# A change to a kernel

A Trainium2 kernel in raw Bass. Each change is traced through the code before it is run; then its result is given, and at the end why.

## The inputs

From the reference program:

~~~python
kernel_name = 'mk_gnn_resnorm_d4_gnn_r32_2a44a5'
~~~

The reference program's inputs, by name, type and shape:

~~~text
x: float32 [3125, 128]
src: int32 [53125]
dst: int32 [53125]
edge_type_8: int32 [53125]
L0_gnn_message_W: float32 [8, 128, 128]
L0_gnn_message_b: float32 [8, 128]
L0_gnn_gru_w_ih: float32 [384, 128]
L0_gnn_gru_w_hh: float32 [384, 128]
L0_gnn_gru_b_ih: float32 [384]
L0_gnn_gru_b_hh: float32 [384]
L1_gnn_W1: float32 [128, 128]
L1_gnn_b1: float32 [128]
L1_gnn_W2: float32 [128, 128]
L1_gnn_b2: float32 [128]
L1_gnn_c1_Wl: float32 [128, 128]
L1_gnn_c1_bl: float32 [128]
L1_gnn_c1_Wr: float32 [128, 128]
L1_gnn_c2_Wl: float32 [128, 128]
L1_gnn_c2_bl: float32 [128]
L1_gnn_c2_Wr: float32 [128, 128]
L2_gnn_weight: float32 [8, 128, 128]
L2_gnn_self_loop_weight: float32 [128, 128]
L2_gnn_bias: float32 [128]
L3_gnn_W: float32 [128, 128]
L3_gnn_att: float32 [4, 64]
L3_gnn_bias: float32 [128]
~~~

## The kernel

This version passes the check below. Parts that the changes do not touch are left out, as marked.

~~~python
import concourse.bass as bass
from concourse import mybir
from concourse.alu_op_type import AluOpType as ALU
from contextlib import ExitStack
F32 = mybir.dt.float32
BF16 = mybir.dt.bfloat16
I32 = mybir.dt.int32
ACT = mybir.ActivationFunctionType
AX = mybir.AxisListType
ds = bass.ds
P = 128
NODES, EDGES, FEAT, TYPES = 3125, 53125, 128, 8
HEADS, HEAD_F = 4, 32
TILES = -(-NODES // P)
PADN = TILES * P
FULL = NODES // P
LASTN = NODES - FULL * P
HALVES = 2
UNIT = HALVES * P
PADE = -(-EDGES // UNIT) * UNIT
PER = PADE // P
LASTP = EDGES - (P - 1) * PER
P_BITS, TYPE_BITS = P.bit_length() - 1, TYPES.bit_length() - 1
SLOTS = 8
GROUP = 5
GROUPS = TILES // GROUP
GW = GROUP * P
AW = 132
TROW = FEAT + HEADS + 6
FAR = 2.0 ** 100
EPS = 1e-5
LAG_TURN, LAG_MASK, LAG_MAX, LAG_SPREAD, LAG_LOGIT, LAG_EXP, LAG_WEIGHT, LAG_SUM, LAG_ADD = 1, 2, 3, 4, 4, 5, 5, 6, 7
LAG_LAST = 7
LEAD = 2
class Cut:
    def __init__(self, halves, uj, skew):
        self.halves, self.edges, self.skew = halves, halves * P, skew
        self.bits = self.edges.bit_length() - 1
        self.rows = PADE // self.edges
        self.units = self.rows + TILES - 1
        self.turns = self.units // SLOTS
        self.uj, self.uq = uj, self.units // uj
        assert self.uq * uj == self.units and self.uq <= P and self.turns * SLOTS == self.units
CHUNKS = Cut(1, 4, 0)
PAIRS = Cut(HALVES, 2, LAG_MAX)
assert GROUPS * GROUP == TILES and 0 < LASTP <= PER
class Unit:
    def __init__(self, cut, turn, at):
        self.cut = cut
        self.n = turn * SLOTS + at
        self.at = at
        self.slot = at % SLOTS
        self.round = turn + at // SLOTS
    def count(self, more=0, k=0):
        return self.n + (1 + more + k * CHUNKS.units)
    def gathered(self, k):
        return self.round * (16 * self.cut.halves) + (self.cut.halves + k * CHUNKS.turns) * 16
    def within(self):
        return not isinstance(self.n, int) or 0 <= self.n < self.cut.units
    def loads(self):
        return not isinstance(self.n, int) or -self.cut.skew <= self.n < self.cut.units
    def after(self, n):
        return not isinstance(self.n, int) or self.n >= n
def over_units(eng, cut, step, lag):
    for b in range(SLOTS):
        step(lambda delay: Unit(cut, 0, b - delay))
    with eng.Fori(1, cut.turns) as turn:
        for b in range(SLOTS):
            step(lambda delay: Unit(cut, turn, b - delay))
    for b in range(lag):
        step(lambda delay: Unit(cut, cut.turns, b - delay))
def build(nc, x, src, dst, etype, L0W, L0b, w_ih, w_hh, b_ih, b_hh, W1, b1, W2, b2, c1l, c1b, c1r,
          c2l, c2b, c2r, L2W, L2S, L2b, L3W, L3a, L3b, out):
    with ExitStack() as ctx:
        def sb(name, shape, dt=F32):
            return ctx.enter_context(nc.sbuf_tensor(name, shape, dt))
        def sem(name):
            return ctx.enter_context(nc.semaphore(name))
        typed_table = nc.dram_tensor("typed_table", (PADN * TYPES, FEAT), F32, kind="Internal").ap()
        node_table = nc.dram_tensor("node_table", (PADN, FEAT), F32, kind="Internal").ap()
        gat_table = nc.dram_tensor("gat_table", (PADN, TROW), F32, kind="Internal").ap()
        list_code = nc.dram_tensor("list_code", (PADE, 1), I32, kind="Internal").ap()
        list_dst = nc.dram_tensor("list_dst", (PADE, 1), I32, kind="Internal").ap()
        unit_tiles = {cut: nc.dram_tensor(f"unit_tiles{cut.halves}", (cut.units, 1), I32, kind="Internal").ap() for cut in (CHUNKS, PAIRS)}
        PS = ctx.enter_context(nc.psum_tensor("PS", [P, 8 * 512], F32))
# ... lines 86 to 133 left out
        def of_cut(name, shape, dt=F32):
            return {cut: sb(f"{name}{cut.halves}", shape(cut), dt) for cut in (CHUNKS, PAIRS)}
        pr = of_cut("pr", lambda c: [c.uq, 3, c.uj])
        prc = of_cut("prc", lambda c: [c.uq, c.uj, TILES])
# ... lines 138 to 146 left out
        tile_at = of_cut("tile_at", lambda c: [1, c.units + 4], I32)
        ix = sb("ix", [P, SLOTS, HALVES], I32)
        g = sb("g", [P, SLOTS, HALVES, TROW])
        oh = sb("oh", [P, SLOTS, HALVES, P])
        ohm = sb("ohm", [P, SLOTS, HALVES, P], BF16)
        ohT = sb("ohT", [P, SLOTS, HALVES, P], BF16)
        aT = sb("aT", [12, SLOTS, HALVES, P], BF16)
        cm = sb("cm", [P, SLOTS, 12])
        lg = sb("lg", [P, SLOTS, 3, HALVES, HEADS])
        bm = sb("bm", [P, SLOTS, 8])
        bmp = sb("bmp", [P, SLOTS, 3, 8], BF16)
        bmr = sb("bmr", [P, SLOTS, 8])
        zero8 = sb("zero8", [P, 8])
        fs = sb("fs", [P, SLOTS, HALVES, 8])
        state = sb("state", [P, TILES + 1, 8])
        wd = sb("wd", [P, SLOTS, HALVES, HEADS])
        dm = sb("dm", [P, SLOTS, HEADS])
        rescale = sb("rescale", [P, SLOTS, HEADS])
        wm = sb("wm", [P, SLOTS, HALVES, HEADS, HEAD_F + 1])
        stats = sb("stats", [P, GROUP, 6])
        mv = sb("mv", [P, GROUP, 2])
# ... lines 168 to 214 left out
        split_ready = sem("split_ready")
        spread, logits, weights, weighted = sem("spread"), sem("logits"), sem("weights"), sem("weighted")
        out_rows, out_written = sem("out_rows"), sem("out_written")
        block = ctx.enter_context(nc.Block())
# ... lines 219 to 221 left out
        def region(r, width=GW):
            return PS[:, 1024 * r:1024 * r + width]
        def bank(b, n=512, p=P):
            return PS[0:p, 512 * b:512 * b + n]
        def acc_cols(tile, n):
            return acc[:, ds(tile * AW, n)]
        @block.sync
        def _(sp):
# ... lines 230 to 239 left out
            def typed(k):
                with sp.Fori(0, GROUPS) as i:
                    for j in range(GROUP):
                        sp.wait_ge(typed_evac[k], i * (2 * GROUP) + 2 * j + 2)
                        sp.dma_start(typed_table[ds(i * (GW * TYPES) + j * P * TYPES, P * TYPES), :].rearrange("(p t) d -> p (t d)", t=TYPES),
                                     typed_out[:, j, :]).then_inc(typed_written[k][j], 16)
            def plain(k):
                with sp.Fori(0, GROUPS) as i:
                    sp.wait_ge(rows_ready[k], i + 1)
                    sp.dma_start(node_table[ds(i * GW, GW), :].rearrange("(j p) d -> p j d", p=P),
                                 rows[:, ds(i * GW, GW)].rearrange("p (j d) -> p j d", d=FEAT)).then_inc(table_written[k + 1], 16)
# ... lines 251 to 267 left out
        def _(pool):
            steps = [0]
            def link(ins):
                steps[0] += 1
                ins.then_inc(pool_seq, 1)
                pool.wait_ge(pool_seq, steps[0])
# ... lines 274 to 307 left out
            with pool.If(disorder > 0):
                pool.wait_ge(place_ready, 1)
                with pool.Fori(0, PER) as t:
                    pool.tensor_copy(scat[:, 0:1], e_pos[:, ds(t, 1)])
                    pool.tensor_copy(scat[:, 1:2], e_code[:, ds(t, 1)])
                    pool.tensor_copy(scat[:, 2:3], e_dst[:, ds(t, 1)]).then_inc(place_ready, 1)
                    pool.wait_ge(place_ready, t + 2)
                    pool.sem_inc(pace, 1)
                    pool.indirect_dma_start(list_code, bass.IndirectOffsetOnAxis(ap=scat[:, 0:1], axis=0),
                                            scat[:, 1:2], None).then_inc(scattered, 16)
                    pool.indirect_dma_start(list_dst, bass.IndirectOffsetOnAxis(ap=scat[:, 0:1], axis=0),
                                            scat[:, 2:3], None).then_inc(scattered, 16)
                    pool.wait_ge(scattered, t * 32 + 32)
                    pool.sem_inc(pace, 1)
            with pool.Else():
                pool.dma_start(list_code.rearrange("(p t) a -> p (t a)", t=PER), e_code[:, :]).then_inc(scattered, 16)
                pool.dma_start(list_dst.rearrange("(p t) a -> p (t a)", t=PER), e_dst[:, :]).then_inc(scattered, 16)
                pool.wait_ge(scattered, 32)
                pool.sem_inc(pace, 1)
            for at, cut in enumerate((CHUNKS, PAIRS)):
                pool.wait_ge(units_ready, at + 1)
                pool.sem_inc(pace, 1)
                code_rows = list_code.rearrange("(r e) a -> r (e a)", e=cut.edges)
                dst_rows = list_dst.rearrange("(r e) a -> r (e a)", e=cut.edges)
                for j in range(cut.uj):
                    where = bass.IndirectOffsetOnAxis(ap=unit_row[cut][:, j:j + 1], axis=0)
                    pool.indirect_dma_start(got_i[cut][:, j, :], None, code_rows, where).then_inc(rows_got[cut], 16)
                    pool.indirect_dma_start(got_i[cut][:, cut.uj + j, :], None, dst_rows, where).then_inc(rows_got[cut], 16)
                pool.dma_start(unit_tiles[cut].rearrange("(j p) a -> p (j a)", p=cut.uq), unit_tile[cut][:, :],
                               allow_slow_non_contiguous=True).then_inc(unit_dma, 16)
            pool.wait_ge(unit_dma, 32)
            for cut in (CHUNKS, PAIRS):
                pool.dma_start(tile_at[cut][:, cut.skew:cut.skew + cut.units], unit_tiles[cut].rearrange("n a -> a n")).then_inc(tiles_loaded, 16)
            split_step = sem("split_step")
            def split(u):
                if not u.within():
                    return
                whole, left = bm[:, u.slot, :], bmr[:, u.slot, :]
                part = [bmp[:, u.slot, n, :] for n in range(3)]
                pool.wait_ge(seg_max, u.count())
                pool.tensor_tensor(part[0], whole, zero8[:, :], ALU.add).then_inc(split_step, 1)
                pool.wait_ge(split_step, u.n * 3 + 1)
                pool.tensor_tensor(left, whole, part[0], ALU.subtract).then_inc(split_step, 1)
                pool.wait_ge(split_step, u.n * 3 + 2)
                pool.tensor_tensor(part[1], left, zero8[:, :], ALU.add).then_inc(split_step, 1)
                pool.wait_ge(split_step, u.n * 3 + 3)
                pool.tensor_tensor(part[2], left, part[1], ALU.subtract).then_inc(split_ready, 1)
            def gathers(k, cut, table, width, written, total):
                for s in written:
                    pool.wait_ge(s, total)
                def gather(u):
                    pool.wait_ge(ix_ready, u.count(0, k))
                    pool.sem_inc(pace, 1)
                    for half in range(cut.halves):
                        pool.indirect_dma_start(g[:, u.slot, half, 0:width], None, table,
                                                bass.IndirectOffsetOnAxis(ap=ix[:, u.slot, half:half + 1], axis=0))\
                            .then_inc(arrived[u.slot], 16)
                def beat(at):
                    u = at(0)
                    if u.within():
                        gather(u)
                    if k == 4:
                        split(at(LEAD + LAG_MAX))
                over_units(pool, cut, beat, LEAD + LAG_MAX if k == 4 else 0)
            gathers(0, CHUNKS, typed_table, FEAT, typed_written[0], 16 * GROUPS)
            gathers(1, CHUNKS, node_table, FEAT, [table_written[1]], 16 * GROUPS)
            gathers(2, CHUNKS, node_table, FEAT, [table_written[2]], 16 * GROUPS)
            gathers(3, CHUNKS, typed_table, FEAT, typed_written[1], 16 * GROUPS)
            gathers(4, PAIRS, gat_table, TROW, [table_written[4]], 16)
        @block.scalar
        def _(act):
            for n, w in ((W1i, W1), (W2i, W2), (C1L, c1l), (C1R, c1r), (C2L, c2l), (C2R, c2r), (L3i, L3W)):
                act.dma_start(wraw[:, n, :], w).then_inc(loaded_w, 16)
            for n, w in ((IH, w_ih), (HH, w_hh)):
                act.dma_start(wraw[:, n:n + 3, :], w.rearrange("(k p) d -> p k d", p=P)).then_inc(loaded_w, 16)
            act.dma_start(L0W_sb[:, :, :], L0W.rearrange("t h d -> h t d")).then_inc(loaded_w, 16)
            act.dma_start(L2W_sb[:, :, :], L2W.rearrange("t h d -> h t d")).then_inc(loaded_w, 16)
            act.dma_start(selfw[:, :], L2S).then_inc(loaded_w, 16)
            act.dma_start(L0b_raw[:, 0, :], L0b.rearrange("t d -> (t d)").partition_broadcast(96)).then_inc(loaded_w, 16)
            act.dma_start(L3b_bc[:, :], L3b.partition_broadcast(P)).then_inc(loaded_w, 16)
            for n, b in ((B_IH, b_ih), (B_HH, b_hh)):
                act.dma_start(bcol[:, n:n + 3], b.rearrange("(k p) -> p k", p=P), allow_slow_non_contiguous=True).then_inc(loaded_w, 16)
            for n, b in ((B1, b1), (B2, b2), (B_C1, c1b), (B_C2, c2b), (B_L2, L2b)):
                act.dma_start(bcol[:, n:n + 1], b.rearrange("(p a) -> p a", a=1), allow_slow_non_contiguous=True).then_inc(loaded_w, 16)
            act.wait_ge(att_zeroed, 1)
            for h in range(HEADS):
                for side in range(2):
                    act.dma_start(att[h * HEAD_F:(h + 1) * HEAD_F, side * HEADS + h:side * HEADS + h + 1],
                                  L3a[h, side * HEAD_F:(side + 1) * HEAD_F].rearrange("(p a) -> p a", a=1), allow_slow_non_contiguous=True).then_inc(loaded_w, 16)
            act.wait_ge(weights_turned, 1)
            act.activation(wT[:, :, :].rearrange("p k d -> p (k d)"), PS[:, 0:12 * FEAT], ACT.Copy).then_inc(weights_ready, 1)
            act.activation(w3a[:, :], bank(4, FEAT + 2 * HEADS), ACT.Copy).then_inc(weights_ready, 1)
            with act.Fori(0, GROUPS) as i:
                act.wait_ge(x_turned, i + 1)
                act.activation(xT[:, ds(i * GW, GW)], region(1), ACT.Copy).then_inc(xT_ready, 1)
            def typed(k):
                def unit(i, j, half, first):
                    u = 2 * j + half
                    act.wait_ge(typed_done[k], i * (2 * GROUP) + u + 1)
                    if not first and half == 0:
                        act.wait_ge(typed_written[k][j], i * 16)
                    act.activation(typed_out[:, j, 512 * half:512 * half + 512], bank(u % 5), ACT.Copy).then_inc(typed_evac[k], 1)
                for j in range(GROUP):
                    for half in range(2):
                        unit(0, j, half, True)
                with act.Fori(1, GROUPS) as i:
                    for j in range(GROUP):
                        for half in range(2):
                            unit(i, j, half, False)
            typed(0)
            for at, (cut, codes) in enumerate(((CHUNKS, unit_code), (PAIRS, unit_src[PAIRS]))):
# ... lines 419 to 422 left out
            def columns(k, cols):
                def beat(u):
                    u = u(0)
                    if u.after(SLOTS):
                        act.wait_ge(product, u.count(-SLOTS, k))
                    act.activation(ix[:, u.slot, 0:1], cols[:, 0, ds(u.n, 1)], ACT.Copy).then_inc(ix_ready, 1)
                over_units(act, CHUNKS, beat, 0)
            def norm(k, i):
                act.wait_ge(var_ready[k], i + 1)
                act.activation(sd[:, :], mv[:, :, 1], ACT.Sqrt, bias=epst[:, 0:1]).then_inc(std_ready[k], 1)
# ... lines 433 to 458 left out
            def sage1(i, first=False, last=False):
                if not last:
                    act.wait_ge(agg_turned[1], i + 1)
                    act.activation(mT[:, :], region(0), ACT.Copy).then_inc(agg_T[1], 1)
                if not first:
                    act.wait_ge(linear2_done[1], i)
                    act.activation(hT[:, ds(i * GW - GW, GW)], region(2), ACT.Relu, bias=bcol[:, B2:B2 + 1]).then_inc(hidden2_T[1], 1)
                if not last:
                    act.wait_ge(linear_done[1], i + 1)
                    act.activation(cT[:, :], region(1), ACT.Relu, bias=bcol[:, B_C1:B_C1 + 1]).then_inc(hidden_T[1], 1)
# ... lines 469 to 473 left out
            def sage2(i, first=False, last=False):
                if not last:
                    act.wait_ge(agg_turned[2], i + 1)
                    act.activation(mT[:, :], region(0), ACT.Copy).then_inc(agg_T[2], 1)
                if not first:
                    norm(2, i - 1)
                if not last:
                    act.wait_ge(linear_done[2], i + 1)
                    act.activation(cT[:, :], region(1), ACT.Relu, bias=bcol[:, B_C2:B_C2 + 1]).then_inc(hidden_T[2], 1)
                if not first:
                    act.wait_ge(x_again[2], i)
                    act.activation(xT[:, ds(i * GW - GW, GW)], region(3), ACT.Copy).then_inc(x_T[2], 1)
# ... lines 486 to 491 left out
            def relational(i, first=False, last=False):
                if not last:
                    act.wait_ge(linear_done[3], i + 1)
                    act.activation(cT[:, :], region(0), ACT.Relu, bias=bcol[:, B_L2:B_L2 + 1]).then_inc(hidden_T[3], 1)
                if not first:
                    norm(3, i - 1)
                    act.wait_ge(x_again[3], i)
                    act.activation(xT[:, ds(i * GW - GW, GW)], region(2), ACT.Copy).then_inc(x_T[3], 1)
# ... lines 500 to 502 left out
            relational(GROUPS, last=True)
            def beat(at):
                w = at(LEAD + LAG_EXP)
                if w.within():
                    act.wait_ge(logits, w.count())
                    act.activation(rescale[:, w.slot, :], dm[:, w.slot, :], ACT.Exp)
                    act.activation(wm[:, w.slot, :, :, HEAD_F], wd[:, w.slot, :, :], ACT.Exp).then_inc(weights, 1)
                u = at(0)
                if u.within():
                    if u.after(SLOTS):
                        act.wait_ge(weighted, u.count(-SLOTS))
                    act.activation(ix[:, u.slot, :], unit_src[PAIRS][:, :, ds(u.n, 1)].rearrange("p a b -> p (a b)"), ACT.Copy).then_inc(ix_ready, 1)
                o = at(LEAD)
                if o.within():
                    act.wait_ge(oh_ready, o.count(0, 4))
                    act.activation(oh[:, o.slot, :, :], ohm[:, o.slot, :, :], ACT.Copy, bias=1.0).then_inc(oh_float, 1)
                t = at(LEAD + LAG_TURN)
                if t.within():
                    act.wait_ge(turned, t.count())
                    act.activation(ohT[:, t.slot, :, :].rearrange("p a e -> p (a e)"), bank(0, UNIT), ACT.Identity, bias=onesf[:, 0:1])
                    act.activation(aT[:, t.slot, :, :].rearrange("p a e -> p (a e)"), PS[0:12, UNIT:2 * UNIT], ACT.Copy).then_inc(turned_sb, 1)
            over_units(act, PAIRS, beat, LEAD + LAG_LAST)
            with act.Fori(0, GROUPS) as i:
                norm(4, i)
        @block.tensor
        def _(pe):
            def turn_group(r, source, i):
                for j in range(GROUP):
                    last = pe.transpose(PS[:, 1024 * r + j * P:1024 * r + (j + 1) * P],
                                        source(i, j), identf[:, :])
                return last
            def linear(r, parts):
                for c0, n in ((0, 512), (512, GW - 512)):
                    for q, (w, feats) in enumerate(parts):
                        last = pe.matmul(PS[:, 1024 * r + c0:1024 * r + c0 + n], w, feats(c0, n),
                                         start=(q == 0), stop=(q == len(parts) - 1))
                return last
            def whole(tile):
                return lambda c0, n: tile[:, c0:c0 + n]
            def of(tile, i):
                return lambda c0, n: tile[:, ds(i * GW + c0, n)]
            def node_tile(i, j):
                return xn[:, ds(i * GW + j * P, P)]
            pe.wait_ge(const_ready, 1)
            pe.wait_ge(loaded_w, 16 * 29)
# ... lines 548 to 556 left out
            def buckets():
                pe.wait_ge(rowtot_ready, 1)
                pe.matmul(bank(6, TILES + 1), onesf[:, :], rowtot[:, :], start=True, stop=True).then_inc(bucket_sums, 1)
                pe.matmul(bank(7, TILES + 1), below[:, :], rowtot[:, :], start=True, stop=True).then_inc(bucket_base, 1)
                pe.wait_ge(bad_ready, 1)
                pe.matmul(bank(5, 1), onesf[:, :], bad[:, 0:1], start=True, stop=True).then_inc(bad_sum, 1)
            def typed(k, w):
                def unit(i, j, half, first):
                    u = 2 * j + half
                    if not (first and u < 5):
                        pe.wait_ge(typed_evac[k], i * (2 * GROUP) + u - 4)
                    last = pe.matmul(bank(u % 5), xT[:, ds(i * GW + j * P, P)],
                                     w[:, 4 * half:4 * half + 4, :].rearrange("p t d -> p (t d)"), start=True, stop=(k == 1))
                    if k == 0:
                        last = pe.matmul(bank(u % 5), onesb[:, :], L0b_parts[:, 512 * half:512 * half + 512], start=False, stop=True)
                    last.then_inc(typed_done[k], 1)
# ... lines 573 to 592 left out
            def sums(k, width):
                def beat(u):
                    u = u(0)
                    pe.wait_ge(oh_ready, u.count(0, k))
                    if u.after(4):
                        pe.wait_ge(acc_done, u.count(-4, k))
                    pe.wait_ge(arrived[u.slot], u.gathered(k))
                    pe.matmul(bank(u.slot % 4, width), oh[:, u.slot, 0, :], g[:, u.slot, 0, 0:width],
                              start=True, stop=True).then_inc(product, 1)
                over_units(pe, CHUNKS, beat, 0)
            sums(0, FEAT + 1)
            pe.wait_ge(acc_done, 1 * CHUNKS.units)
# ... lines 605 to 669 left out
            for i in range(GROUPS + 1):
# ... lines 671 to 679 left out
                if i > 0:
# ... lines 681 to 685 left out
                    WA = FEAT + 2 * HEADS
                    for j in range(GROUP):
                        at = 3072 + (j * WA if j < 3 else 512 + (j - 3) * WA)
                        last = pe.matmul(PS[:, at:at + WA], xT[:, ds(i * GW - GW + j * P, P)], w3a[:, :], start=True, stop=True)
                    last.then_inc(rows_turned_back[3], 1)
            pe.wait_ge(rows_ready[3], GROUPS)
            def beat(at):
                f = at(LAG_SPREAD)
                if f.within():
                    pe.wait_ge(split_ready, f.count())
                    if f.after(1):
                        pe.wait_ge(logits, f.count(-1))
                    for half in range(HALVES):
                        last = pe.matmul(PS[:, 2560 + 24 * half:2584 + 24 * half], ohT[:, f.slot, half, :],
                                         bmp[:, f.slot, :, :].rearrange("p k c -> p (k c)"), start=True, stop=True)
                    last.then_inc(spread, 1)
                s = at(LAG_SUM)
                if s.within():
                    pe.wait_ge(oh_float, s.count())
                    pe.wait_ge(weighted, s.count())
                    if s.after(2):
                        pe.wait_ge(acc_done, s.count(-2, 4))
                    for half in range(HALVES):
                        last = pe.matmul(bank(6 + s.slot % 2, AW), oh[:, s.slot, half, :], wm[:, s.slot, half, :, :].rearrange("p h f -> p (h f)"),
                                         start=(half == 0), stop=(half == HALVES - 1))
                    last.then_inc(product, 1)
                m = at(LAG_MASK)
                if m.within():
                    pe.wait_ge(turned_sb, m.count())
                    if m.after(2):
                        pe.wait_ge(seg_max, m.count(-2))
                    for half in range(HALVES):
                        b = 1 + 2 * (m.slot % 2) + half
                        pe.matmul(bank(b), ohm[:, m.slot, half, :], ident4[:, :, :].rearrange("p h e -> p (h e)"), start=True, stop=True)
                        for h in range(HEADS):
                            last = pe.matmul(PS[:, 512 * b + h * P:512 * b + (h + 1) * P], headsel[:, h, :], aT[:, m.slot, half, :],
                                             start=False, stop=True, skip_group_check=True)
                    last.then_inc(masked, 1)
                t = at(LAG_TURN)
                if t.within():
                    pe.wait_ge(oh_ready, t.count(0, 4))
                    if t.after(1):
                        pe.wait_ge(turned_sb, t.count(-1))
                    pe.wait_ge(arrived[t.slot], t.gathered(4))
                    for half in range(HALVES):
                        pe.matmul(PS[:, half * P:(half + 1) * P], ohm[:, t.slot, half, :], identb[:, :], start=True, stop=True)
                    for half in range(HALVES):
                        last = pe.matmul(PS[0:12, UNIT + half * P:UNIT + (half + 1) * P],
                                         g[:, t.slot, half, FEAT + HEADS:TROW].bitcast(BF16), identb[:, :], start=True, stop=True)
                    last.then_inc(turned, 1)
            over_units(pe, PAIRS, beat, LAG_LAST)
        @block.vector
        def _(dve):
            steps = [0]
            def link(ins):
                steps[0] += 1
                ins.then_inc(dve_seq, 1)
                dve.wait_ge(dve_seq, steps[0])
# ... lines 744 to 759 left out
            dve.scalar_tensor_tensor(out=e_code[:, :], in0=e_code[:, :], scalar=float(TYPES), in1=e_type[:, :],
                                     op0=ALU.mult, op1=ALU.add).then_inc(code_ready, 1)
            link(dve.tensor_single_scalar(e_bkt[:, :], e_dst[:, :], P_BITS, ALU.arith_shift_right))
            link(dve.tensor_single_scalar(e_next[:, :], e_next[:, :], P_BITS, ALU.arith_shift_right))
# ... lines 764 to 774 left out
            CNT, END, START, FIRST, LAST, NUM, PEND, PSTART, SHIFT, HAS, ZERO = range(11)
            NO, TILE, ROW = range(3)
            def units_of(cut):
# ... lines 778 to 783 left out
                link(dve.scalar_tensor_tensor(out=bk[:, NUM, :], in0=bk[:, NUM, :], scalar=1.0, in1=bk[:, HAS, :],
                                              op0=ALU.add, op1=ALU.mult))
                link(dve.tensor_tensor_scan(bk[:, PEND, :], bk[:, NUM, :], bk[:, ZERO, :], 0.0, ALU.add, ALU.add))
                link(dve.tensor_tensor(bk[:, PSTART, :], bk[:, PEND, :], bk[:, NUM, :], ALU.subtract))
# ... lines 788 to 790 left out
                def per_tile(ap):
                    return ap.unsqueeze(1).broadcast_to(shape)
                def per_unit(ap):
                    return ap.unsqueeze(2).broadcast_to(shape)
                link(dve.tensor_tensor(prc[cut][:, :, :], per_unit(pr[cut][:, NO, :]), per_tile(bk[0:cut.uq, PEND, 0:TILES]), ALU.is_ge))
                link(dve.tensor_reduce(pr[cut][:, TILE, :], prc[cut][:, :, :], AX.X, ALU.add))
                link(dve.tensor_tensor(prd[cut][:, :, :], per_unit(pr[cut][:, TILE, :]), per_tile(lane[0:cut.uq, 0:TILES]), ALU.is_equal))
                link(dve.tensor_tensor(prd[cut][:, :, :], prd[cut][:, :, :], per_tile(bk[0:cut.uq, SHIFT, 0:TILES]), ALU.mult))
                link(dve.tensor_reduce(pr[cut][:, ROW, :], prd[cut][:, :, :], AX.X, ALU.add))
                link(dve.tensor_tensor(pr[cut][:, ROW, :], pr[cut][:, ROW, :], pr[cut][:, NO, :], ALU.add))
                link(dve.tensor_copy(unit_tile[cut][:, :], pr[cut][:, TILE, :]))
                return dve.tensor_scalar(unit_row[cut][:, :], pr[cut][:, ROW, :], float(cut.rows - 1), None, ALU.min)
            dve.wait_ge(bucket_base, 1)
            link(dve.tensor_copy(bk[:, CNT, :], bank(6, TILES + 1)))
# ... lines 805 to 814 left out
            with dve.If(disorder > 0):
# ... lines 816 to 818 left out
                with dve.Fori(0, TILES + 1) as b:
# ... lines 820 to 823 left out
                    dve.scalar_tensor_tensor(out=e_cum[:, :], in0=e_cum[:, :], scalar=base[:, ds(b, 1)], in1=e_f[:, :],
                                             op0=ALU.add, op1=ALU.mult).then_inc(sort_seq, 1)
                    dve.wait_ge(sort_seq, b * 4 + 5)
                    dve.tensor_tensor(e_pos[:, :], e_pos[:, :], e_cum[:, :], ALU.add).then_inc(sort_seq, 1)
# ... lines 828 to 834 left out
            for cut in (CHUNKS, PAIRS):
# ... lines 836 to 838 left out
                link(dve.tensor_copy(got_f[cut][:, 0:cut.uj, :], got_i[cut][:, 0:cut.uj, :]))
                link(dve.tensor_scalar(pr[cut][:, TILE, :], pr[cut][:, TILE, :], float(-P), None, ALU.mult))
                for j in range(cut.uj):
                    ins = dve.tensor_scalar(got_f[cut][:, cut.uj + j, :], got_i[cut][:, cut.uj + j, :], pr[cut][:, TILE, j:j + 1], None, ALU.add)
# ... lines 843 to 846 left out
            def one_hot(k, u):
                if u.after(SLOTS):
                    dve.wait_ge(product, u.count(-SLOTS, k))
                dve.tensor_scalar(oh[:, u.slot, 0, :], lane[:, :], unit_dst[CHUNKS][:, 0, ds(u.n, 1)], None, ALU.is_equal).then_inc(oh_ready, 1)
            def one_hot_less_one(u):
                if u.after(SLOTS):
                    dve.wait_ge(product, u.count(-SLOTS, 4))
                for half in range(HALVES):
                    last = dve.tensor_scalar(ohm[:, u.slot, half, :], laneb[:, :], unit_dst[PAIRS][:, half, ds(u.n, 1)], 1.0,
                                             ALU.is_equal, ALU.subtract)
                last.then_inc(oh_ready, 1)
            tile_registers = [[dve.alloc_register(f"tile{q}_{n}") for n in range(4)] for q in range(2)]
            def tile_of(u, load):
                q, place = divmod((u.at + u.cut.skew) % 8, 4)
                if load and place == 0:
                    dve.load(tile_registers[q], tile_at[u.cut][0:1, ds(u.n + u.cut.skew, 4)])
                return dve.snap(tile_registers[q][place], min_val=0, max_val=TILES)
            def sums(k, width):
                dve.memset(acc[:, :], 0.0).then_inc(acc_zero, 1)
                dve.wait_ge(acc_zero, k + 1)
                def beat(at):
                    now, add = at(0), at(4)
                    if now.within():
                        one_hot(k, now)
                    if add.within():
                        tile = tile_of(add, True)
                        dve.wait_ge(product, add.count(0, k))
                        if add.after(1):
                            dve.wait_ge(acc_done, add.count(-1, k))
                        dve.tensor_tensor(acc_cols(tile, width), acc_cols(tile, width), bank(add.slot % 4, width),
                                          ALU.add).then_inc(acc_done, 1)
                over_units(dve, CHUNKS, beat, 4)
            class Seq:
                def __init__(self, s, per):
                    self.s, self.per, self.i, self.n = s, per, 0, 0
                def begin(self, i):
                    self.i, self.n = i, 0
                def __call__(self, ins):
                    self.n += 1
                    ins.then_inc(self.s, 1)
                    dve.wait_ge(self.s, self.i * self.per + self.n)
                def end(self):
                    assert self.n == self.per, self.n
            def norm(k, i, seq, source, target):
# ... lines 891 to 899 left out
                for j in range(GROUP):
                    ins = dve.tensor_scalar(target(i, j), source(j), mv[:, j, 0:1], rs[:, j:j + 1], ALU.subtract, ALU.mult)
                return ins
            def new_x(i, j):
                return xn[:, ds(i * GW + j * P, P)]
            sums(0, FEAT + 1)
            dve.wait_ge(acc_done, 1 * CHUNKS.units)
# ... lines 907 to 910 left out
            def gru(i, first=False, last=False):
# ... lines 912 to 916 left out
                if not last:
# ... lines 918 to 921 left out
                    seq_a(dve.scalar_tensor_tensor(out=u1[:, :], in0=region(3), scalar=bcol[:, B_HH + 2:B_HH + 3], in1=gr[:, :],
                                                   op0=ALU.add, op1=ALU.mult))
                    dve.wait_ge(gates_done, i * 4 + 4)
                    dve.tensor_tensor(u2[:, :], u1[:, :], region(0), ALU.add).then_inc(n_pre, 1)
                    dve.wait_ge(n_ready, i + 1)
                    seq_a(dve.tensor_tensor(u1[:, :], xT[:, cols], gn[:, :], ALU.subtract))
                    dve.wait_ge(gates_rz, i * 2 + 2)
                    seq_a(dve.tensor_tensor(u1[:, :], u1[:, :], gz[:, :], ALU.mult))
                    seq_a(dve.tensor_tensor(u1[:, :], u1[:, :], gn[:, :], ALU.add))
                    dve.tensor_tensor(u1[:, :], u1[:, :], xT[:, cols], ALU.add).then_inc(y_T[0], 1)
# ... lines 932 to 939 left out
            def mean(k, i):
                dve.tensor_tensor(mn[:, :].rearrange("p (j d) -> p j d", d=P),
                                  acc[:, ds(i * (GROUP * AW), GROUP * AW)].rearrange("p (j a) -> p j a", a=AW)[:, :, 0:P],
                                  rdeg[:, ds(i * GROUP, GROUP)].unsqueeze(2).broadcast_to([P, GROUP, P]), ALU.mult)\
                    .then_inc(mean_ready[k], 1)
            sums(1, FEAT)
            dve.wait_ge(acc_done, 2 * CHUNKS.units)
            def sage1(i, first=False, last=False):
                if not last:
                    if not first:
                        dve.wait_ge(agg_turned[1], i)
                    mean(1, i)
                if not first:
                    dve.wait_ge(rows_turned_back[1], i)
                    dve.tensor_copy(rows[:, ds(i * GW - GW, GW)], region(3)).then_inc(rows_ready[1], 1)
# ... lines 955 to 961 left out
            def sage2(i, first=False, last=False):
                if not last:
                    mean(2, i)
                if not first:
                    seq_sage.begin(i - 1)
                    dve.wait_ge(y_turned[2], i)
                    norm(2, i - 1, seq_sage, lambda j: PS[:, 2048 + j * P:2048 + (j + 1) * P], new_x).then_inc(x_ready[2], 1)
                    seq_sage.end()
                if not last:
                    dve.wait_ge(hidden_T[2], i + 1)
                    dve.tensor_tensor(u1[:, :], xT[:, ds(i * GW, GW)], cT[:, :], ALU.add).then_inc(y_T[2], 1)
# ... lines 973 to 975 left out
            sage2(GROUPS, last=True)
            sums(3, FEAT)
            dve.wait_ge(acc_done, 4 * CHUNKS.units)
            seq_rel = Seq(sem("dve_rel"), 2)
            rows_t = rows[:, :].rearrange("p (t d) -> p t d", d=TROW)
            def relational(i, first=False, last=False):
                if not first:
                    seq_rel.begin(i - 1)
                    dve.wait_ge(y_turned[3], i)
                    norm(3, i - 1, seq_rel, lambda j: PS[:, 1024 + j * P:1024 + (j + 1) * P], new_x).then_inc(x_ready[3], 1)
                    seq_rel.end()
                if not last:
                    dve.wait_ge(hidden_T[3], i + 1)
                    dve.tensor_tensor(u1[:, :], xT[:, ds(i * GW, GW)], cT[:, :], ALU.add).then_inc(y_T[3], 1)
                if not first:
                    dve.wait_ge(rows_turned_back[3], i)
                    WA = FEAT + 2 * HEADS
                    for at, t0, n in ((3072, 0, 3), (3584, 3, 2)):
                        p = PS[:, at:at + n * WA].rearrange("p (t d) -> p t d", d=WA)
                        dve.tensor_copy(rows[:, ds(i * (GROUP * TROW) + (t0 - GROUP) * TROW, n * TROW)].rearrange("p (t d) -> p t d", d=TROW)[:, :, 0:FEAT + HEADS],
                                        p[:, :, 0:FEAT + HEADS])
                        ins = dve.tensor_copy(state[:, ds(i * GROUP + (t0 - GROUP), n), 0:HEADS], p[:, :, FEAT + HEADS:WA])
                    ins.then_inc(rows_ready[3], 1)
            relational(0, first=True)
            with dve.Fori(1, GROUPS) as i:
                relational(i)
            relational(GROUPS, last=True)
            dve.wait_ge(rows_ready[3], GROUPS)
            score = rows_t[:, :, FEAT:FEAT + HEADS]
            part = [rows[:, :].bitcast(BF16).rearrange("p (t d) -> p t d", d=2 * TROW)[:, :, 2 * (FEAT + HEADS) + j:2 * TROW:3] for j in range(3)]
            link(dve.tensor_copy(part[0], score))
            link(dve.tensor_tensor(spl[:, 0, :, :], score, part[0], ALU.subtract))
            link(dve.tensor_copy(part[1], spl[:, 0, :, :]))
            link(dve.tensor_tensor(spl[:, 1, :, :], spl[:, 0, :, :], part[1], ALU.subtract))
            dve.tensor_copy(part[2], spl[:, 1, :, :]).then_inc(gat_rows, 1)
            dve.memset(state[:, TILES, :], 0.0)
            link(dve.tensor_tensor(spl[:, 0, :, :], score, state[:, 0:TILES, 0:HEADS], ALU.add))
            link(dve.scalar_tensor_tensor(out=state[:, 0:TILES, HEADS:2 * HEADS], in0=spl[:, 0, :, :], scalar=0.2,
                                          in1=spl[:, 0, :, :], op0=ALU.mult, op1=ALU.max))
            dve.memset(acc[:, TILES * AW:], 0.0)
            acc_f = acc[:, 0:TILES * AW].rearrange("p (t h f) -> p t h f", t=TILES, h=HEADS)
            dve.memset(acc_f[:, :, :, HEAD_F:HEAD_F + 1].rearrange("p t h f -> p (t h) f"), 1.0)
            dve.tensor_copy(acc_f[:, :, :, 0:HEAD_F], rows_t[:, :, 0:FEAT].rearrange("p t (h f) -> p t h f", h=HEADS))\
                .then_inc(acc_zero, 1)
            dve.wait_ge(acc_zero, 5)
            max_step, max_kept, logit_step, rescaled = sem("max_step"), sem("max_kept"), sem("logit_step"), sem("rescaled")
            def beat(at):
                now, m, e, w, a = at(0), at(LAG_MAX), at(LAG_LOGIT), at(LAG_WEIGHT), at(LAG_ADD)
                do_now, do_m, do_e, do_w, do_a = (u.within() for u in (now, m, e, w, a))
                f = fs[:, e.slot, :, :]
                if do_m:
                    s = m.slot
                    dve.wait_ge(masked, m.count())
                    dve.tensor_reduce(cm[:, s, 0:4], bank(1 + 2 * (s % 2), 1024).rearrange("p (a h e) -> p h a e", a=HALVES, h=HEADS),
                                      AX.XY, ALU.max).then_inc(max_step, 1)
                if m.loads():
                    tile_m = tile_of(m, True)
                if do_m:
                    here = state[:, ds(tile_m, 1), :].rearrange("p a b -> p (a b)")
                if do_a:
                    tile_a = tile_of(a, False)
                    sums_here = acc_cols(tile_a, AW)
                    if a.after(1):
                        dve.wait_ge(acc_done, a.count(-1, 4))
                    dve.tensor_tensor(sums_here.rearrange("p (h f) -> p h f", h=HEADS), sums_here.rearrange("p (h f) -> p h f", h=HEADS),
                                      rescale[:, a.slot, :].unsqueeze(2).broadcast_to([P, HEADS, HEAD_F + 1]), ALU.mult)\
                        .then_inc(rescaled, 1)
                if do_e:
                    dve.wait_ge(spread, e.count())
                    dve.tensor_reduce(f, bank(5, 24 * HALVES).rearrange("p (a k c) -> p a c k", a=HALVES, k=3), AX.X, ALU.add)\
                        .then_inc(logit_step, 1)
                if do_m:
                    if m.after(1):
                        dve.wait_ge(max_kept, m.count(-1))
                    dve.wait_ge(max_step, m.n * 5 + 1)
                    dve.tensor_tensor(cm[:, s, 4:8], cm[:, s, 0:4], here[:, 0:4], ALU.add).then_inc(max_step, 1)
                if do_e:
                    dve.wait_ge(logit_step, e.n * 4 + 1)
                    dve.tensor_tensor(lg[:, e.slot, 0, :, :], g[:, e.slot, :, FEAT:FEAT + HEADS], f[:, :, 0:4], ALU.add).then_inc(logit_step, 1)
                if do_m:
                    dve.wait_ge(max_step, m.n * 5 + 2)
                    dve.scalar_tensor_tensor(out=cm[:, s, 8:12], in0=cm[:, s, 4:8], scalar=0.2, in1=cm[:, s, 4:8],
                                             op0=ALU.mult, op1=ALU.max).then_inc(max_step, 1)
                if do_e:
                    dve.wait_ge(logit_step, e.n * 4 + 2)
                    dve.scalar_tensor_tensor(out=lg[:, e.slot, 1, :, :], in0=lg[:, e.slot, 0, :, :], scalar=0.2, in1=lg[:, e.slot, 0, :, :],
                                             op0=ALU.mult, op1=ALU.max).then_inc(logit_step, 1)
                if do_m:
                    dve.wait_ge(max_step, m.n * 5 + 3)
                    dve.tensor_tensor(bm[:, s, 4:8], cm[:, s, 8:12], here[:, 4:8], ALU.max).then_inc(max_step, 1)
                if do_e:
                    dve.wait_ge(logit_step, e.n * 4 + 3)
                    dve.tensor_tensor(lg[:, e.slot, 2, :, :], lg[:, e.slot, 1, :, :], f[:, :, 4:8], ALU.subtract).then_inc(logit_step, 1)
                if do_m:
                    dve.wait_ge(max_step, m.n * 5 + 4)
                    dve.tensor_scalar(bm[:, s, 0:4], here[:, 0:4], 1.0, None, ALU.mult).then_inc(seg_max, 1)
                    dve.tensor_tensor(dm[:, s, :], here[:, 4:8], bm[:, s, 4:8], ALU.subtract).then_inc(max_step, 1)
                if do_e:
                    dve.wait_ge(logit_step, e.n * 4 + 4)
                    dve.tensor_scalar(wd[:, e.slot, :, :], lg[:, e.slot, 2, :, :], 0.0, None, ALU.min).then_inc(logits, 1)
                if do_now:
                    one_hot_less_one(now)
                if do_m:
                    dve.wait_ge(max_step, m.n * 5 + 5)
                    dve.tensor_scalar(here[:, 4:8], bm[:, s, 4:8], 1.0, None, ALU.mult).then_inc(max_kept, 1)
                if do_a:
                    dve.wait_ge(rescaled, a.count())
                    dve.wait_ge(product, a.count(0, 4))
                    dve.tensor_tensor(sums_here, sums_here, bank(6 + a.slot % 2, AW), ALU.add).then_inc(acc_done, 1)
                if do_w:
                    dve.wait_ge(weights, w.count())
                    dve.tensor_tensor(wm[:, w.slot, :, :, 0:HEAD_F], g[:, w.slot, :, 0:FEAT].rearrange("p a (h f) -> p a h f", h=HEADS),
                                      wm[:, w.slot, :, :, HEAD_F:HEAD_F + 1].broadcast_to([P, HALVES, HEADS, HEAD_F]), ALU.mult)\
                        .then_inc(weighted, 1)
            over_units(dve, PAIRS, beat, LAG_LAST)
            dve.wait_ge(acc_done, 4 * CHUNKS.units + PAIRS.units)
            accv = acc[:, 0:TILES * AW].rearrange("p (t h f) -> p t h f", t=TILES, h=HEADS)
            link(dve.tensor_scalar(den[:, :, :], accv[:, :, :, HEAD_F], 1e-10, None, ALU.max))
            link(dve.reciprocal(den[:, :, :], den[:, :, :]))
            seq = Seq(sem("dve_out"), 5)
            with dve.Fori(0, GROUPS) as i:
                seq.begin(i)
                here = acc[:, ds(i * (GROUP * AW), GROUP * AW)].rearrange("p (q f) -> p q f", f=HEAD_F + 1)
                seq(dve.tensor_tensor(u1[:, :].rearrange("p (q f) -> p q f", f=HEAD_F), here[:, :, 0:HEAD_F],
                                      den[:, ds(i * GROUP, GROUP), :].rearrange("p t h -> p (t h)").unsqueeze(2)
                                      .broadcast_to([P, GROUP * HEADS, HEAD_F]), ALU.mult))
                seq(dve.tensor_tensor(u1[:, :].rearrange("p (j d) -> p j d", d=P), u1[:, :].rearrange("p (j d) -> p j d", d=P),
                                      L3b_bc[:, :].unsqueeze(1).broadcast_to([P, GROUP, P]), ALU.add))
                seq(dve.tensor_tensor(u1[:, :], u1[:, :], xn[:, ds(i * GW, GW)], ALU.add))
                norm(4, i, seq, lambda j: u1[:, j * P:(j + 1) * P],
                     lambda i, j: rows[:, ds(i * GW + j * P, P)]).then_inc(out_rows, 1)
                dve.wait_ge(out_rows, i + 1)
                seq.end()
_INS = ['x', 'src', 'dst', 'edge_type_8', 'L0_gnn_message_W', 'L0_gnn_message_b', 'L0_gnn_gru_w_ih', 'L0_gnn_gru_w_hh',
        'L0_gnn_gru_b_ih', 'L0_gnn_gru_b_hh', 'L1_gnn_W1', 'L1_gnn_b1', 'L1_gnn_W2', 'L1_gnn_b2', 'L1_gnn_c1_Wl',
        'L1_gnn_c1_bl', 'L1_gnn_c1_Wr', 'L1_gnn_c2_Wl', 'L1_gnn_c2_bl', 'L1_gnn_c2_Wr', 'L2_gnn_weight',
        'L2_gnn_self_loop_weight', 'L2_gnn_bias', 'L3_gnn_W', 'L3_gnn_att', 'L3_gnn_bias']
def kernel(**inputs):
    import numpy as _np
    import concourse.bacc as _bacc
    from concourse import mybir as _mybir
    from concourse.bass_utils import run_bass_kernel_spmd as _run
    nc = _bacc.Bacc("TRN2", target_bir_lowering=False, num_devices=1)
    arrays, args = {}, []
    for name in _INS:
        a = _np.ascontiguousarray(inputs[name])
        arrays[f"in_{name}_dram"] = a
        args.append(nc.dram_tensor(f"in_{name}_dram", a.shape, _mybir.dt.from_np(a.dtype), kind="ExternalInput").ap())
    args.append(nc.dram_tensor("out_0_dram", (NODES, FEAT), F32, kind="ExternalOutput").ap())
    build(nc, *args)
    r = _run(nc, [arrays], core_ids=[0])
    return r.results[0]["out_0_dram"]
~~~

## The check

Each version is built for the chip and then run in the instruction-level simulator with its race detector on. The run must end, and the outputs must be finite and agree with the reference within bounds. A version can fail by a data race, a semaphore race, a deadlock, NaN or inf, wrong values, a read of memory that it has not written, or a refusal by the build. The simulator fills memory that was never written with NaN and refuses most reads of bytes that still belong to an earlier tile.

## Change 1, to the kernel above

~~~diff
--- before.py
+++ after.py
@@ -352,6 +352,13 @@
                 pool.tensor_tensor(part[1], left, zero8[:, :], ALU.add).then_inc(split_step, 1)
                 pool.wait_ge(split_step, u.n * 3 + 3)
                 pool.tensor_tensor(part[2], left, part[1], ALU.subtract).then_inc(split_ready, 1)
+            def weigh(u):
+                if not u.within():
+                    return
+                pool.wait_ge(weights, u.count())
+                pool.tensor_tensor(wm[:, u.slot, :, :, 0:HEAD_F], g[:, u.slot, :, 0:FEAT].rearrange("p a (h f) -> p a h f", h=HEADS),
+                                   wm[:, u.slot, :, :, HEAD_F:HEAD_F + 1].broadcast_to([P, HALVES, HEADS, HEAD_F]), ALU.mult)\
+                    .then_inc(weighted, 1)
             def gathers(k, cut, table, width, written, total):
                 for s in written:
                     pool.wait_ge(s, total)
@@ -368,7 +375,8 @@
                         gather(u)
                     if k == 4:
                         split(at(LEAD + LAG_MAX))
-                over_units(pool, cut, beat, LEAD + LAG_MAX if k == 4 else 0)
+                        weigh(at(LEAD + LAG_WEIGHT))
+                over_units(pool, cut, beat, LEAD + LAG_WEIGHT if k == 4 else 0)
             gathers(0, CHUNKS, typed_table, FEAT, typed_written[0], 16 * GROUPS)
             gathers(1, CHUNKS, node_table, FEAT, [table_written[1]], 16 * GROUPS)
             gathers(2, CHUNKS, node_table, FEAT, [table_written[2]], 16 * GROUPS)
@@ -1020,8 +1028,8 @@
             dve.wait_ge(acc_zero, 5)
             max_step, max_kept, logit_step, rescaled = sem("max_step"), sem("max_kept"), sem("logit_step"), sem("rescaled")
             def beat(at):
-                now, m, e, w, a = at(0), at(LAG_MAX), at(LAG_LOGIT), at(LAG_WEIGHT), at(LAG_ADD)
-                do_now, do_m, do_e, do_w, do_a = (u.within() for u in (now, m, e, w, a))
+                now, m, e, a = at(0), at(LAG_MAX), at(LAG_LOGIT), at(LAG_ADD)
+                do_now, do_m, do_e, do_a = (u.within() for u in (now, m, e, a))
                 f = fs[:, e.slot, :, :]
                 if do_m:
                     s = m.slot
@@ -1035,6 +1043,7 @@
                 if do_a:
                     tile_a = tile_of(a, False)
                     sums_here = acc_cols(tile_a, AW)
+                    dve.wait_ge(weights, a.count())
                     if a.after(1):
                         dve.wait_ge(acc_done, a.count(-1, 4))
                     dve.tensor_tensor(sums_here.rearrange("p (h f) -> p h f", h=HEADS), sums_here.rearrange("p (h f) -> p h f", h=HEADS),
@@ -1082,11 +1091,6 @@
                     dve.wait_ge(rescaled, a.count())
                     dve.wait_ge(product, a.count(0, 4))
                     dve.tensor_tensor(sums_here, sums_here, bank(6 + a.slot % 2, AW), ALU.add).then_inc(acc_done, 1)
-                if do_w:
-                    dve.wait_ge(weights, w.count())
-                    dve.tensor_tensor(wm[:, w.slot, :, :, 0:HEAD_F], g[:, w.slot, :, 0:FEAT].rearrange("p a (h f) -> p a h f", h=HEADS),
-                                      wm[:, w.slot, :, :, HEAD_F:HEAD_F + 1].broadcast_to([P, HALVES, HEADS, HEAD_F]), ALU.mult)\
-                        .then_inc(weighted, 1)
             over_units(dve, PAIRS, beat, LAG_LAST)
             dve.wait_ge(acc_done, 4 * CHUNKS.units + PAIRS.units)
             accv = acc[:, 0:TILES * AW].rearrange("p (t h f) -> p t h f", t=TILES, h=HEADS)
~~~

### Trace

1. The diff, in order.
- Hunk 1 adds `weigh(u)` on the Pool queue. It waits `weights`, reads `g[..., 0:FEAT]` and `wm[..., HEAD_F]`, writes `wm[..., 0:HEAD_F]` and increments `weighted`.
- Hunk 2 calls it at delay LEAD + LAG_WEIGHT = 7 and lengthens the tail of phase 4 from 5 beats to 7.
- Hunk 3 drops `w` and `do_w` from the vector beat.
- Hunk 4 adds `dve.wait_ge(weights, a.count())` before the rescale multiply.
- Hunk 5 removes the vector multiply with its wait on `weights` and its increment of `weighted`.
- No buffer, bank or semaphore is new.

2. Is the instruction legal on its new engine? All three operands are fp32 in SBUF: `wm` is [P, 8, 2, 4, 33], `g` is [P, 8, 2, TROW]. After the slot is fixed, the shape is [128, 2, 4, 32], which is partitions plus three free dims, and the broadcast is a zero step on the last one. No PSUM operand appears, so the Trainium skill's ban on GpSimd touching PSUM (PSUM page) is not met. Each Q7 core reads and writes only its own 16 partitions. The write covers columns 0..31 of each 33-wide head and the `wm` read covers column 32, so the two are disjoint.

3. Trip counts of `weigh`. The prologue has b = 0..7, giving units -7..0, so `within()` keeps only unit 0 at b = 7. A loop trip with turn = 1, b = 0 gives n = 1, slot (0-7)%8 = 1. The tail b = 0..6 gives n = units-7..units-1. All units are weighed exactly once. In the tail `gather` is off because n >= units; `split` at delay 5 covers units-5..units-1 in b = 0..4 and is off at b = 5, 6. `split_step` keeps its three increments per unit. The total on `weighted` is still PAIRS.units.

4. Who makes the inputs ready for `weigh(n)`? `pool.wait_ge(weights, u.count())` asks for n+1. The scalar queue increments it on the `ACT.Exp` into `wm[..., HEAD_F]`, after `wait_ge(logits, w.count())`. `logits` for n follows `dve.wait_ge(spread, e.count())`, and `spread` for n is issued by PE after that unit's turn, with `pe.wait_ge(arrived[t.slot], t.gathered(4))`. So the gathered bytes have landed, with the full count per slot, before Pool reads them. The chain of waits carries the order; queue position is not needed.

5. Can the next gather overwrite `g` while Pool reads it? Gather(n+8) waits `ix_ready` for n+8. The scalar queue produces that after `act.wait_ge(weighted, u.count(-SLOTS))`, which is n+1 completions of `weigh`. The wait closes this, though the gather sits on the same queue as the multiply. The vector read of `g` scores is before `logits`, hence also before.

6. Can Pool write `wm[slot]` while PE still reads unit n-8? `weigh(n)` follows `logits` n, issued at vector beat n+4. The preceding vector beat n+3 contained `dve.wait_ge(product, a.count(0, 4))` with a = n-4. Product n-8 is therefore complete. The same chain guards the scalar write of column 32. For the reading side, `pe.wait_ge(weighted, s.count())` orders both Pool's columns and, through Pool's own wait, the scalar column.

7. What else did the removed vector wait on `weights` protect? At beat c it guarded unit c-5; the rescale reads a = c-7. The new line asks for weights of c-7 before the multiply reads `rescale`, so the read is ordered. Rewrites: `dm[m.slot]` at beat c is unit c-3, whose slot was last read for c-11; `wd[e.slot]` is c-4, last read for c-12. Weights up to c-8 were waited at the previous beat, so both are safe. In the other direction, scalar writes `rescale` for n after `logits` n, by which time the vector queue has waited `rescaled` for n-4, covering n-8.

8. What did a vector-side `weighted` give PE and scalar by transitivity? PE's bank reuse has its own waits: banks 6 and 7 wait `acc_done` for s-2, bank 5 waits `logits` for f-1, banks 1 to 4 wait `seg_max` for m-2. `oh` is rewritten by scalar after `oh_ready`, which the vector queue gives only after product n-8. `ohm` is rewritten after product n-8, and PE had waited `oh_float`. None leaned on `weighted` coming from the vector queue.

9. Is there a deadlock? Take Pool beat b. `gather(b)` needs ix b, hence weighted b-8, made in Pool beat b-1: earlier in the queue. `split(b-5)` needs `seg_max` of vector beat b-2. `weigh(b-7)` needs scalar beat b's first work, whose `logits` b-7 is vector beat b-3. On scalar this work precedes the wait for ix b.

10. The reverse direction, at vector beat c. It needs weights c-7 (scalar beat c, fed by vector beat c-3), masked c-3 (PE beat c-1), spread c-4 (PE beat c) and product c-7 (PE beat c-1). PE beat c-1 needs `weighted` c-7, which is Pool beat c, and split c-5, also Pool beat c. PE beat c starts with split c-4, Pool beat c+1, needing `seg_max` of vector beat c-1. Pool beat c+1 needs ix c+1, from scalar beat c+1 after logits c-6 (vector beat c-2) and weighted c-7. Scalar beat c waits oh c-2 (vector c-2) and turned c-3 (PE beat c-2). Every arrow goes to an earlier vector beat, so no cycle closes.

11. First and last trips. With b = 7: `weigh(0)` after `gather(7)`; ix 7 needs no `weighted`. At b = 8, ix 8 needs `weighted` >= 1, already issued. In the tail, vector b = 6 adds units-1, needing product of units-1, PE tail b = 5, needing weighted units-1, Pool tail b = 6, needing weights from scalar tail b = 6 and logits from vector tail b = 3. It ends.

12. Could `weighted` be met by different increments? All its increments come from one queue, one per unit, in order; the vector queue no longer touches it. `split_step` waits in between are on a separate semaphore with unchanged counts. Port sharing between VectorE and GpSimd costs time only, by the Trainium skill's SBUF page.

13. Weighing up: arithmetic is the same fp32 multiply, so values should not move. The riskiest new access is Pool's read of `g` against the gather of n+8, closed by `act.wait_ge(weighted, u.count(-SLOTS))`; the rescale read is closed by the added `dve.wait_ge(weights, a.count())`. No fault was found, and the forecast is a pass.

Verdict before the run: it passes the check (chance of passing: 88 in 100).

### Result

The version passed the check.

## Why change 1 passed

A near version failed with a data race:

~~~text
RaceCondition: Single-core race (core 0)
READ(rescale) without proper synchronization with prior op WRITE(rescale) which is Activation instruction #3370, but this READ is only synchronized with Activation instructions through #3369.
Prior Instruction I-2189 : ACT Activation wait:S[logits]>=229 out=[dt.float32@rescale_set+16:[[32, 128], [1, 4]]] in=[dt.float32@dm_set+16:[[32, 128], [1, 4]], 0, 1, 0] func=ActivationFunctionType.Exp 
[cut]
~~~

From that version to this one:

~~~diff
--- before.py
+++ after.py
@@ -1044,4 +1044,5 @@
                     tile_a = tile_of(a, False)
                     sums_here = acc_cols(tile_a, AW)
+                    dve.wait_ge(weights, a.count())
                     if a.after(1):
                         dve.wait_ge(acc_done, a.count(-1, 4))
~~~

The weak point is the vector queue's read of `rescale`. The scalar queue's first `ACT.Exp` writes it with no increment. Only the next activation, on `wm`, increments `weights`. The change removes the vector wait on `weights`, and `dve.wait_ge(weights, a.count())` restores it before the multiply.

The near version differs by that line alone. Its message names slot 4 (offset 16, four columns per slot) and `logits` >= 229, so unit 228.

PAIRS has 208 + 24 = 232 units. While `do_m` holds, the vector wait on `masked` for unit c-3 already covers unit c-7. PE waits `weighted` for c-7 earlier in the beat that makes `masked` for c-3. That lasts through a = 227, where m = 231. At a = 228, m = 232 is outside. The waits passed by then reach only `product` of 227 and `spread` of 230, and PE issues the latter before its `weighted` wait for 228. This matches the message's missing last activation.

By the code, units 228 to 231 need the added line. The rule comes from the code and the message: a read must follow a wait that covers its own unit's write.

On a chip. No chip run of this version is shown, and a pass in the simulator leaves that open.

The trace in hindsight. The forecast was right. Step 7 decided it: the rescale reads unit c-7 and the new line asks for that unit's `weights`. It did not work out that earlier beats were also covered through `masked`, nor that units 228 to 231 alone depend on the line. The run settles steps 2, 9 to 11 and 12 for the checker: the build accepts the multiply on Pool, the beats end, and `weighted` raises no semaphore race. No step rested on left-out lines.

To carry over. When an instruction moves to another queue and takes its wait along, list what else that wait ordered on the old queue. Test the tail beats too, where the guarded waits that gave the order indirectly are switched off.
